# Six graph-convolution and attention layers over 128 graphs of 64 nodes

A Trainium2 kernel in raw Bass, and a series of changes to it. Each change is traced through the code, then its result is given.

The kernel runs six phases over 16 groups of 512 rows: graph layers in phases 0, 1, 3 and 4, attention in phases 2 and 5. In each phase `sweep` walks the groups on Tensor, Scalar, Vector and Pool, and a body finishes group g while it starts F and prepares X, the next two groups; SP loads inputs and stores results through the four-slot x_ring. Each kind of step has its own semaphore, and `Steps.at` turns a group and a step number into the count to wait for, starting from LEAD = 32. The loads of x, z and the adjacency and the stores are counted by `Loads`, each on an even and an odd semaphore. The last group of each phase but the last already starts the next phase's lead group; where the kind changes between graph layers and attention, it does so in a crossing body (to_att, to_gcn).

## The inputs

The reference program's inputs, by name, type and shape:

~~~text
x: float32 [128, 64, 384]
adj: float32 [128, 64, 64]
L0_gnn_W_left: float32 [2, 384, 384]
L0_gnn_W_right: float32 [2, 384, 384]
L0_gnn_W_lin: float32 [2, 384, 384]
L0_gnn_b_lin: float32 [2, 384]
L0_gnn_ln_a: float32 [2, 384]
L0_gnn_ln_b: float32 [2, 384]
L1_gnn_Wq: float32 [384, 384]
L1_gnn_bq: float32 [384]
L1_gnn_Wk: float32 [384, 384]
L1_gnn_bk: float32 [384]
L1_gnn_Wv: float32 [384, 384]
L1_gnn_bv: float32 [384]
L1_gnn_beta: float32 []
L2_gnn_Wl: float32 [2, 384, 384]
L2_gnn_bl: float32 [2, 384]
L2_gnn_Ws: float32 [2, 384, 384]
L2_gnn_bs: float32 [2, 384]
L2_gnn_Wr: float32 [2, 384, 384]
L2_gnn_br: float32 [2, 384]
L2_gnn_ln_w: float32 [2, 384]
L2_gnn_ln_b: float32 [2, 384]
L3_gnn_Wq: float32 [384, 384]
L3_gnn_Wk: float32 [384, 384]
L3_gnn_Wv: float32 [384, 384]
L3_gnn_bv: float32 [384]
L3_gnn_Wo: float32 [384, 384]
L3_gnn_bo: float32 [384]
~~~

## The kernel

This version passes the check below. Parts that the changes do not touch are left out, as marked.

~~~python
import itertools
from contextlib import ExitStack
import numpy as np
import concourse.bass as bass
from concourse import mybir
F32 = mybir.dt.float32
F32R = mybir.dt.float32r
ALU = mybir.AluOpType
ACT = mybir.ActivationFunctionType
AX = mybir.AxisListType
P = 128
S = 64
H = 384
C = H // P
B = 128
T = 4
GT = T * P
NG = B * S // GT
HEADS = 12
HD = H // HEADS
HC = P // HD
PAIRS = HEADS // 2
LOOP = NG // 2 - 1
LEAD = 32
TEMPER = float(np.sqrt(H))
SCALE1 = 1.0 / float(np.sqrt(np.float32(HD)))
SCALE3 = H ** -0.5
UNBIAS = float(np.sqrt(H / (H - 1.0)))
MASKED = -9000000000000000.0
LN_EPS = 1e-5
(V_L0B0, V_L0B1, V_L0A0, V_L0A1, V_L0N0, V_L0N1, V_BQ, V_BK, V_BV, V_BL0, V_BL1, V_BS0, V_BS1, V_BR0, V_BR1,
 V_G0, V_G1, V_N0, V_N1, V_BV3, V_BO3) = range(21)
K_ID, K_SIDE, K_TRI = range(3)
PHASES = [
# ... lines 35 to 46 left out
COLS = [r for ph in PHASES for r in ph["cols"]]
class Group:
    def __init__(self, n, turn, p, lead=False):
        self.n, self.turn, self.p, self.lead = n, turn, p, lead
    def __add__(self, d):
        return Group(self.n, self.turn, self.p + d)
    @property
    def par(self):
        return self.p % 2
    @property
    def index(self):
        return self.turn * 2 + self.p
    @property
    def slot(self):
        return ((self.turn + self.p // 2) % 2) * 2 + self.p % 2
    @property
    def kind(self):
        return PHASES[self.n]["kind"]
    @property
    def third(self):
        return self.kind == "att3"
    @property
    def att(self):
        return self.kind.startswith("att")
    @property
    def norm(self):
        return PHASES[self.n]["norm"]
    @property
    def second(self):
        return PHASES[self.n]["second"]
class Steps:
    def __init__(self, sem):
        self.sem, self.per, self.base = sem, [], [LEAD]
    def at(self, g, k):
        per = self.per[g.n]
        return g.turn * (2 * per) + (g.p * per + k + 1 + self.base[g.n])
# ... lines 83 to 85 left out
class Loads:
    def __init__(self, sems):
        self.sems, self.base = sems, [1]
    def sem(self, g):
        return self.sems[g.par]
    def at(self, g):
        return g.turn * 16 + 16 * (g.p // 2 + 1 + self.base[g.n])
    def add_phase(self, used):
        self.base.append(self.base[-1] + (NG // 2 if used else 0))
def graph_layers(nc, x_in, adj, adj_q, adj_t, w_all, v_all, v_cols, beta, masks, x_mid, z_mid, out):
# ... lines 96 to 100 left out
    with ExitStack() as ctx:
        def sb(name, shape, dt=F32):
            return ctx.enter_context(nc.sbuf_tensor(name, shape, dt))
        def sem(name):
            return ctx.enter_context(nc.semaphore(name))
# ... lines 106 to 118 left out
        WM, HM = C * H, C * (GT + S)
# ... lines 120 to 134 left out
        ROOM = 12352
        room = sb("room", [P, ROOM])
        psum = ctx.enter_context(nc.psum_tensor("psum", [P, 8, 512], F32))
# ... lines 138 to 140 left out
        SMALL_ATT = 4 * C * GT + 2 * HEADS * S + PAIRS * P + 2 * H + 16
        UPPER = SMALL_ATT + 8 * HEADS + 16
        SMALL = UPPER + T * H + 3 * T * S + 2 * T * S
# ... lines 144 to 187 left out
        lin3 = (lin_l, lin_s, lin_r)
        names = ("bn ag ve rstd nb z relu hi lo pp evac_t evac_n s stt mxr absr sub ex sm ri n0 tp pt av o "
                 "olo y xr xb bm bm2 aup alt t1 t2 t3 um nm dd dg dT dT2 cx cc bs ba rp rr vv sq dn rc nbb z1 m1 m2 m3 th mu ninth fs di").split()
        st = {n: Steps(sem(f"{n}_done")) for n in names}
        ld = {n: Loads([sem(f"{n}_even"), sem(f"{n}_odd")]) for n in "x_in z_in adj_in adj_in2 stored".split()}
        settled = sem("settled")
        boot, mask_in, par_in = sem("boot"), sem("mask_in"), sem("par_in")
        col_in, w_split = sem("col_in"), sem("w_split")
        w_in = [sem("w_in_even"), sem("w_in_odd")]
        v_set = sem("v_set")
        blocks_set = sem("blocks_set")
        init_done = sem("init_done")
        A = {n: s.at for n, s in st.items()}
        def done(ins, name):
            return ins.then_inc(st[name].sem, 1)
        def after(eng, name, g, k):
            eng.wait_ge(st[name].sem, A[name](g, k))
        def settle(eng):
            eng.sem_inc(settled, 1)
        def steps_of(ph):
            kind = ph["kind"]
            used = "th hi lo pp evac_n s ex tp " + {
                "gnn": "relu evac_t aup mu t3 dT cx bs ba rp sq dn rc nbb z1 ",
                "gcn": "relu ninth fs um nm dd dg sm di dT cx cc bs ba rp rr vv sq nbb z1 ",
                "att1": "evac_t stt mxr sub ri pt av o xr bm bm2 ",
                "att3": "evac_t stt mxr absr sub sm rc ri n0 pt av o olo y xb xr ",
# ... lines 214 to 226 left out
            if kind == "gcn":
                per["dT"], per["cx"], per["fs"] = 3, 2, 2
            if ph["kind"].startswith("att"):
                per["tp"] = per["pt"] = 2 * T
            return per
        for ph in PHASES:
            for name, per in steps_of(ph).items():
                st[name].add_phase(per)
            for name, loads in ld.items():
                loads.add_phase(bool(ph["norm"]) if name == "z_in" else ph["kind"] == "gnn" if name == "adj_in2" else True)
        def result_of(G):
            return "z1" if PHASES[G.n]["first"] else "xr"
        def sweep(eng, n, body, cross=None):
            with eng.Fori(0, LOOP) as turn:
                for p in (0, 1):
                    g = Group(n, turn, p)
                    body(g, g + 1, g + 2)
            g, h = Group(n, LOOP, 0), Group(n, LOOP, 1)
            if n + 1 == len(PHASES):
                body(g, h, None)
                body(h, None, None)
            else:
                lead = Group(n + 1, 0, 0, lead=True)
                body(g, h, lead)
                (cross or body)(h, lead, lead + 1)
        def rows(G):
            return rows_all[:, 0:5] if G.n % 2 == 0 else rows_all[:, 5:8]
        def w_slot(G, m):
            return (0, 1, 2)[m] if G.n % 2 == 0 else (3, 4, 5, 0)[m]
        def emptied(eng, X, c):
            after(eng, "lo" if X.att else "relu", X, c)
        def bank_of(G, slot):
            return pp[(G.p + 1 + slot) % 2]
# ... lines 260 to 262 left out
        T_SLOT, N_SLOT, H_SLOT = (0, 1, 2, 3, 4, 5), (6, 10, 11, 12), (7, 8, 9)
# ... lines 264 to 269 left out
        G_SLOT, GH_SLOT = (0, 1, 2, 3, 4, 5, 6, 7, 11, 12, 13, 14), (8, 9, 10)
        def par_total(n):
            return 16 * sum(len(p["rows"]) for p in PHASES[:n + 1])
# ... lines 273 to 276 left out
        def _(sp):
            def load_x(g, index):
                src = x_view[0 if g.n < 2 else 1]
                sp.wait_ge(ld["stored"].sem(g), ld["stored"].at(g + -4))
                sp.dma_start(x_ring[:, bass.ds(g.slot, 1)].rearrange("p a t f -> p (a t) f"),
                             src[bass.ds(index, 1)].rearrange("a p t f -> p (a t) f")).then_inc(
                                 ld["x_in"].sem(g), 16)
            def load_z(g, index):
                after(sp, "th", g + -1, C - 1)
                sp.dma_start(z_sb[:], x_view[2][bass.ds(index, 1)].rearrange("a p t f -> p (a t) f")).then_inc(
                    ld["z_in"].sem(g), 16)
            def load_adj(g, index):
                view = adjq_view if g.kind == "gnn" else adjc_view
                sp.dma_start(adjc[:, g.par], view[bass.ds(index, 1)].rearrange(
                    "a p t k -> p (a t) k")).then_inc(ld["adj_in"].sem(g), 16)
                if g.kind == "gnn":
                    sp.dma_start(biasc[:, g.par], adjt_view[bass.ds(index, 1)].rearrange(
                        "a p t q -> p (a t) q")).then_inc(ld["adj_in2"].sem(g), 16)
            def load_w(n, m):
                k = w_total(n - 1) + m
                if k >= 2:
                    sp.wait_ge(w_split, 2 * (k - 1))
                sp.dma_start(w_raw[:, k % 2], w_view[PHASES[n]["mats"][m]]).then_inc(w_in[k % 2], 16)
            def load_rows(n):
                for i, r in enumerate(PHASES[n]["rows"]):
                    sp.dma_start(rows(Group(n, 0, 0))[:, i], v_all[r:r + 1, :].to_broadcast([P, H])).then_inc(par_in, 16)
            def store(g):
                after(sp, result_of(g), g, T - 1)
                dst = x_view[2] if PHASES[g.n]["first"] else x_view[3] if g.n == len(PHASES) - 1 else x_view[1]
                sp.dma_start(dst[bass.ds(g.index, 1)].rearrange("a p t f -> p (a t) f"),
                             x_ring[:, bass.ds(g.slot, 1)].rearrange("p a t f -> p (a t) f")).then_inc(
                                 ld["stored"].sem(g), 16)
            def body(g, X, Z):
                if X and X.norm:
                    load_z(X, X.index)
                store(g)
                if X:
                    load_adj(X, X.index)
                if Z:
                    load_x(Z, Z.index)
            sp.wait_ge(boot, 1)
            sp.dma_start(x_ring[:, 0], x_view[0][0]).then_inc(ld["x_in"].sem(Group(0, 0, 0)), 16)
            sp.dma_start(mask[:], masks.rearrange("m p f -> p m f")).then_inc(mask_in, 16)
            sp.dma_start(beta_sb[:], beta.to_broadcast([P, 1])).then_inc(mask_in, 16)
            load_w(0, 0)
            load_w(0, 1)
            sp.wait_ge(init_done, 1)
            load_x(Group(0, 0, 1), 1)
            load_w(0, 2)
            for i, r in enumerate(COLS):
                sp.dma_start(cols_all[:, i], v_cols[r]).then_inc(col_in, 16)
            load_rows(0)
            for p in (0, 1):
                load_adj(Group(0, 0, p), p)
            for p in (2, 3):
                load_x(Group(0, 0, p), p)
            for n in range(len(PHASES)):
                with sp.Fori(0, LOOP - 1) as turn:
                    for p in (0, 1):
                        g = Group(n, turn, p)
                        body(g, g + 2, g + 4)
                more = n + 1 < len(PHASES)
                for k in range(4):
                    g = Group(n, LOOP - 1 + k // 2, k % 2)
                    nxt = Group(n + 1, 0, k) if more else None
                    if more and k == 0:
                        load_rows(n + 1)
                        load_w(n + 1, 0)
# ... lines 345 to 350 left out
            for par in (0, 1):
                sp.wait_ge(ld["stored"].sems[par], 16 * ld["stored"].base[-1])
        @block.gpsimd
        def _(pool):
            for s in st.values():
                pool.sem_inc(s.sem, LEAD)
            for s in ld.values():
                for q in s.sems:
                    pool.sem_inc(q, 16)
            nc.gpsimd.memset(halfs[:, 0], 0.5).then_inc(boot, 1)
            nc.gpsimd.memset(halfs[:, 1], -0.5).then_inc(init_done, 1)
            pool.wait_ge(init_done, 1)
            pool.wait_ge(mask_in, 32)
            def norm_root(g):
                if g.norm:
                    return
                after(pool, "ve", g, 0)
                after(pool, "z", g, -1)
                done(nc.gpsimd.tensor_tensor(rstd[:], ve[:], halfs[:, 1], ALU.pow), "rstd")
            def n_sides(g):
                pool.wait_ge(ld["adj_in"].sem(g), ld["adj_in"].at(g))
                pool.wait_ge(ld["adj_in2"].sem(g), ld["adj_in2"].at(g))
                after(pool, "mu", g + -1, 0)
                after(pool, "dT", g + -1, 0)
                side = mask[:, K_SIDE].rearrange("p (s k) -> p s k", k=S)
                done(nc.gpsimd.tensor_tensor(sides[:, :, 0], biasc[:, g.par],
                                             side[:, 0].unsqueeze(1).to_broadcast([P, T, S]), ALU.mult), "aup")
                done(nc.gpsimd.tensor_tensor(sides[:, :, 1], adjc[:, g.par],
                                             side[:, 1].unsqueeze(1).to_broadcast([P, T, S]), ALU.mult), "aup")
            def n_keep_d(g):
                after(pool, "ex", g, 0)
                after(pool, "cx", g + -1, 1)
                after(pool, "aup", g, 1)
                done(nc.gpsimd.tensor_tensor(d_k, et, biasc[:, g.par], ALU.mult), "dT")
# ... lines 385 to 388 left out
            def affine(g, t):
                y_t, r = (y4, 1) if g.kind == "gnn" else (y4c, 3)
                after(pool, "z1", g, t)
                done(nc.gpsimd.tensor_tensor(y_t[:, t], y_t[:, t], rows(g)[:, r], ALU.mult), "m1")
                after(pool, "m1", g, t)
                done(nc.gpsimd.tensor_tensor(y_t[:, t], y_t[:, t], rows(g)[:, r + 1], ALU.add), "m2")
# ... lines 395 to 419 left out
            def a_add(g, t):
                x_t = x_ring[:, bass.ds(g.slot, 1), t].rearrange("p a f -> p (a f)")
                if t == 0:
                    pool.wait_ge(ld["x_in"].sem(g), ld["x_in"].at(g))
                    after(pool, "z", g, T - 1)
                if g.third:
# ... lines 426 to 448 left out
            def c_attend(G):
                pool.wait_ge(ld["adj_in"].sem(G), ld["adj_in"].at(G))
                after(pool, "ex", G, T - 1)
                entry = G.lead and G.n == 3
                if not entry:
                    after(pool, "tp", G + -1, 0)
                    after(pool, "sm", G + -1, 0)
                done(nc.gpsimd.tensor_tensor(dm, es, adjc[:, G.par], ALU.mult), "dd")
                after(pool, "dd", G, 0)
                if not entry:
                    after(pool, "di", G + -1, 0)
                eye = mask[:, K_TRI, S:2 * S].unsqueeze(1).to_broadcast([P, T, S])
                done(nc.gpsimd.tensor_tensor(dj, dm, eye, ALU.mult), "dg")
            def c_sigma(g):
                after(pool, "vv", g, 0)
                after(pool, "nbb", g + -1, 0)
                after(pool, "z1", g + -1, T - 1)
                done(nc.gpsimd.tensor_tensor(scl4c, vv4, halfs[:, 1], ALU.pow), "sq")
            def c_body(g, F, X):
                c_sigma(g)
                if F:
                    c_attend(F)
                if X:
                    norm_root(X)
                if g.second:
                    for t in range(T):
                        affine(g, t)
            def to_att(g, F, X):
                (n_sigma if g.kind == "gnn" else c_sigma)(g)
                norm_root(X)
                for t in range(T):
                    affine(g, t)
                a_shift(F, 0)
                a_shift(F, 1)
                a_weigh(F, 0)
            def to_gcn(g, F, X):
# ... lines 485 to 491 left out
                a_add(g, 3)
            first = Group(0, 0, 0)
            norm_root(first)
            norm_root(first + 1)
            nc.gpsimd.memset(lin[:, :, H:H + 1], 1.0).then_inc(blocks_set, 1)
            pool.wait_ge(blocks_set, 1)
            pool.wait_ge(par_in, par_total(0))
            n_sides(first)
            n_keep_d(first)
            nc.gpsimd.memset(v_x[:], 0.0).then_inc(v_set, 1)
            pool.wait_ge(v_set, 1)
            for e in (0, 1):
                nc.gpsimd.memset(v_x[e * S:(e + 1) * S, :, :, :, 2 * HD + e:2 * HD + e + 1], 1.0).then_inc(v_set, 1)
            pool.wait_ge(v_set, 3)
            for n in range(len(PHASES)):
                pool.wait_ge(par_in, par_total(n))
                sweep(pool, n, *((n_body,), (n_body, to_att), (a_body, to_gcn), (c_body,), (c_body, to_att), (a_body,))[n])
        @block.tensor
        def _(pe):
            pe.wait_ge(boot, 1)
            pe.wait_ge(mask_in, 32)
            ident = mask[:, K_ID]
            def split_ready(G, m):
                if G.lead:
                    pe.wait_ge(w_split, 2 * (w_total(G.n - 1) + m + 1))
            def turn(X, c, dst):
                if c == 0:
                    if X.norm:
                        pe.wait_ge(ld["z_in"].sem(X), ld["z_in"].at(X))
                    else:
                        after(pe, "z", X, T - 1)
# ... lines 523 to 618 left out
            def a_part(G, j, X):
# ... lines 620 to 656 left out
                split_ready(G, m)
                dst = bank_of(G, (A3_SLOT if third else A1_SLOT)[j])
                if j < 2 * C:
                    project(G, dst, m, c_out=j % C)
                else:
                    project(G, dst, m, row=(j - 2 * C) * P)
            def a_score(g, t):
                if t == 0:
                    after(pe, "evac_t", g, 2 * C - 1)
                if t == 0 and g.lead and not g.third:
                    pe.wait_ge(st["mu"].sem, st["mu"].base[g.n])
                    pe.wait_ge(st["z1"].sem, st["z1"].base[g.n])
                elif t == 0 and g.lead:
                    pe.wait_ge(st["ex"].sem, st["ex"].base[g.n])
                    pe.wait_ge(st["dT"].sem, st["dT"].base[g.n])
                    pe.wait_ge(st["cc"].sem, st["cc"].base[g.n])
                after(pe, "stt", g, t - 1)
                for c in range(C):
                    for a in (0, 1):
                        own = slice(t * P + a * S, t * P + (a + 1) * S)
                        for j in range(HC):
                            r = slice(j * HD, (j + 1) * HD)
                            mm = nc.tensor.matmul(psum[a * S:(a + 1) * S, 2 + j, c * S:(c + 1) * S],
                                                  q_T[r, g.par, c, own], k_T[r, g.par, c, own],
                                                  start=True, stop=True, skip_group_check=True)
                done(mm, "s")
            def a_turn_p(g, t, half):
                if half == 0:
                    after(pe, "n0" if g.third else "ex", g, t)
# ... lines 686 to 784 left out
            def c_part(G, j, X):
                if j == 0:
                    after(pe, "lo", G, C - 1)
                if j == 3 * T - 1:
                    after(pe, "ninth", G, 0)
                if j < 2:
                    after(pe, "evac_n", G + -1, 10 + j)
                elif j < 8 or j >= 10:
                    after(pe, "evac_n", G, j - 2)
                elif X:
                    emptied(pe, X, j - 7)
                else:
                    after(pe, "evac_n", G, 15 - j)
                m, t = divmod(j, T)
                split_ready(G, m)
                project(G, bank_of(G, G_SLOT[j]), m, row=t * P + (S if m == 2 else 0))
            def c_score(G):
                after(pe, "relu", G, C - 1)
                if G.lead:
                    pe.wait_ge(st["stt"].sem, st["stt"].base[G.n])
                if not (G.lead and G.n == 3):
                    after(pe, "ex", G + -1, T - 1)
                for t in range(T):
                    for c in range(C):
                        for a in (0, 1):
                            hh = h_full[:, G.par, c, t * P + a * S:t * P + (a + 1) * S]
                            mm = nc.tensor.matmul(psum[a * S:(a + 1) * S, 2, t * S:(t + 1) * S], hh, hh,
                                                  start=(c == 0), stop=(c == C - 1))
                done(mm, "s")
# ... lines 814 to 846 left out
            def c_body(g, F, X):
                if F:
                    c_part(F, 0, X)
                c_mix(g)
                if F:
                    c_part(F, 1, X)
                    c_score(F)
                    for j in range(2, 6):
                        c_part(F, j, X)
                    c_turn_d(F)
                    c_part(F, 6, X)
                    c_part(F, 7, X)
                    if X:
                        for c in range(C):
                            c_turn(F, X, c)
                    for j in range(8, 3 * T):
                        c_part(F, j, X)
            def to_att(g, F, X):
                a_part(F, 0, X)
                (n_mix if g.kind == "gnn" else c_mix)(g)
                for j in range(1, 6):
                    a_part(F, j, X)
                a_turn(F, X, 0)
                a_part(F, 6, X)
                a_turn(F, X, 1)
                pe.wait_ge(v_set, 3)
                a_score(F, 0)
                a_part(F, 7, X)
                a_turn(F, X, 2)
                a_part(F, 8, X)
                a_score(F, 1)
                a_part(F, 9, X)
            def to_gcn(g, F, X):
# ... lines 880 to 903 left out
                a_turn_p(g, 3, 1)
                c_part(F, 9, X)
                c_turn_d(F)
                a_mix(g, 3)
                c_part(F, 10, X)
                c_part(F, 11, X)
                pe.wait_ge(st["o"].sem, st["o"].base[F.n])
            lead = Group(0, 0, 0, lead=True)
            for c in range(C):
                if c == 2:
                    emptied(pe, lead, 0)
                turn(lead, c, turn_bank(Group(0, 0, 1), c))
            for j in range(2 * C + 1):
                n_part(lead, j, None)
# ... lines 918 to 925 left out
        def _(act):
            act.wait_ge(boot, 1)
            def cols(G):
                return cols_all[:, COLS.index(PHASES[G.n]["cols"][0]):]
            def normed(g, *ts):
                if g.norm:
                    return
                for t in ts:
                    if t == 0:
                        after(act, "nb", g, 0)
                        after(act, "th", g + -1, C - 1)
                    settle(act)
                    done(nc.scalar.activation(z_sb[:, t], x_ring[:, bass.ds(g.slot, 1), t].rearrange(
                        "p a f -> p (a f)"), ACT.Identity, bias=negb[:, t:t + 1], scale=rstd[:, t:t + 1]), "z")
            def take_h(F, X, c):
                after(act, "th", X, c)
                src = turn_bank(F, c)
                if X.att:
                    done(nc.scalar.activation(h_hi2[X.par][:, c], src, ACT.Relu), "hi")
                elif X.norm:
                    done(nc.scalar.activation(h_full[:, X.par, c], src, ACT.Relu, bias=cols(X)[:, 1, c:c + 1],
                                              scale=cols(X)[:, 0, c:c + 1]), "relu")
                else:
                    done(nc.scalar.activation(h_full[:, X.par, c], src, ACT.Relu), "relu")
# ... lines 950 to 975 left out
            def n_body(g, F, X):
# ... lines 977 to 985 left out
                if X:
                    normed(X, 0, 1, 2)
                keep(5)
                if X:
                    normed(X, 3)
                    for c in range(C):
                        take_h(F, X, c)
                if F:
                    n_exps(F)
            def a_keep(G, j):
                after(act, "pp", G, j)
                if G.lead and j == 0:
                    act.wait_ge(st["cx"].sem, st["cx"].base[G.n])
                m, c = divmod(j, C)
                dst = (k_T, q_T)[m][:, G.par, c]
                src = bank_of(G, (A3_SLOT if G.third else A1_SLOT)[j])
                if G.third:
                    ins = nc.scalar.activation(dst, src, ACT.Identity)
                else:
                    ins = nc.scalar.activation(dst, src, ACT.Identity, bias=cols(G)[:, m, c:c + 1])
                done(ins, "evac_t")
            def a_exps(g, t):
                after(act, "sub", g, t)
                done(nc.scalar.activation(s_sb[:, t % 2], s_sb[:, t % 2], ACT.Exp), "ex")
            def a_keep_p(g, t, half):
                after(act, "tp", g, 2 * t + half)
                after(act, "av", g, t - 1)
                done(nc.scalar.activation(p_T[:, 3 * half:3 * half + 3].rearrange("p i q -> p (i q)"), tp,
                                          ACT.Identity), "pt")
# ... lines 1015 to 1019 left out
            def a_body(g, F, X):
                def turned(j):
                    if F:
                        a_keep(F, j)
# ... lines 1024 to 1058 left out
            def c_exps(G):
                for t in range(T):
                    if t == 0:
                        after(act, "um", G, 0)
                        after(act, "dd", G + -1, 0)
                        after(act, "rp", G + -2, 0)
                    done(nc.scalar.activation(es[:, t], psum[:, 2, t * S:(t + 1) * S], ACT.Exp, scale=1.0 / TEMPER,
                                              bias=nms4[:, G.par, t:t + 1], accum_out=esum4[:, G.par, t:t + 1]), "ex")
            def ninth_graph(G):
                after(act, "lo", G, C - 1)
                nc.scalar.activation(h_hi9[G.par][:, :, GT:], h_hi9[G.par][:, :, 0:S].bitcast(F32), ACT.Identity)
                done(nc.scalar.activation(h_lo9[G.par][:, :, GT:], h_lo9[G.par][:, :, 0:S].bitcast(F32),
                                          ACT.Identity), "ninth")
            def c_body(g, F, X):
                if F:
                    ninth_graph(F)
                    c_exps(F)
                scaled(g, 0, 1, 2, 3)
                if X:
                    normed(X, 0, 1, 2, 3)
                    for c in range(C):
                        take_h(F, X, c)
            def to_att(g, F, X):
                a_keep(F, 0)
                scaled(g, 0, 1)
                a_keep(F, 1)
                scaled(g, 2, 3)
                a_keep(F, 2)
                normed(X, 0)
                a_keep(F, 3)
                normed(X, 1, 2)
                a_keep(F, 4)
                normed(X, 3)
                a_keep(F, 5)
                for c in range(C):
                    take_h(F, X, c)
                a_exps(F, 0)
            def to_gcn(g, F, X):
# ... lines 1097 to 1103 left out
                a_keep_p(g, 1, 1)
                normed(X, 1, 2, 3)
                a_keep_p(g, 2, 0)
                a_exps(g, 3)
                a_keep_p(g, 2, 1)
                c_exps(F)
                for c in range(C):
                    take_h(F, X, c)
                a_keep_p(g, 3, 0)
                a_keep_p(g, 3, 1)
            lead = Group(0, 0, 0, lead=True)
            normed(lead, 0, 1, 2, 3)
            for c in range(C):
                take_h(lead + 1, lead, c)
            for j in range(2 * C):
                n_keep(lead, j)
            normed(lead + 1, 0, 1, 2, 3)
            for c in range(C):
                take_h(lead, lead + 1, c)
            n_exps(lead)
            act.wait_ge(col_in, 16 * len(COLS))
            for n in range(len(PHASES)):
                sweep(act, n, *((n_body,), (n_body, to_att), (a_body, to_gcn), (c_body,), (c_body, to_att), (a_body,))[n])
        @block.vector
        def _(dve):
            dve.wait_ge(boot, 1)
            dve.wait_ge(mask_in, 32)
            def stats_of(g, *halves):
                if g.norm:
                    return
                for half in halves:
                    if half == 0:
                        dve.wait_ge(ld["x_in"].sem(g), ld["x_in"].at(g))
                        after(dve, "ag", g, -1)
                        settle(dve)
                    for t in (2 * half, 2 * half + 1):
                        done(nc.vector.bn_stats(stats[:, t], x_ring[:, bass.ds(g.slot, 1), t].rearrange(
                            "p a f -> p (a f)")), "bn")
                    if half == 1:
                        after(dve, "bn", g, T - 1)
                        after(dve, "nb", g, -1)
                        settle(dve)
                        for t in range(T):
                            done(nc.vector.bn_aggr(mv[:, t], stats[:, t]), "ag")
                        after(dve, "ag", g, T - 1)
                        after(dve, "rstd", g, -1)
                        done(nc.vector.tensor_scalar(ve[:], mv[:, :, 1], LN_EPS, None, ALU.add), "ve")
            def shift_of(g):
                if g.norm:
                    return
                after(dve, "rstd", g, 0)
                after(dve, "z", g, -1)
                done(nc.vector.scalar_tensor_tensor(out=negb[:], in0=mv[:, :, 0], scalar=-1.0, in1=rstd[:],
                                                    op0=ALU.mult, op1=ALU.mult), "nb")
            def split_h(F, X, c):
                hi, lo = h_hi2[X.par][:, c], h_lo2[X.par][:, c]
                if X.att:
                    after(dve, "hi", X, c)
                    done(nc.vector.scalar_tensor_tensor(out=lo, in0=turn_bank(F, c), scalar=0.0, in1=hi.bitcast(F32),
                                                        op0=ALU.max, op1=ALU.subtract), "lo")
                else:
                    src = h_full[:, X.par, c]
                    after(dve, "relu", X, c)
                    done(nc.vector.tensor_copy(hi, src), "hi")
                    after(dve, "hi", X, c)
                    done(nc.vector.tensor_tensor(lo, src, hi.bitcast(F32), ALU.subtract), "lo")
            def split_w(n, *ms):
                for m in ms:
                    k = w_total(n - 1) + m
                    g = Group(n, 0, 0)
                    raw, hi, lo = w_raw[:, k % 2], w_hi[w_slot(g, m)], w_lo[w_slot(g, m)]
                    dve.wait_ge(w_in[k % 2], 16 * (k // 2 + 1))
                    if m == 3:
                        dve.wait_ge(st["pp"].sem, st["pp"].base[n])
                    nc.vector.tensor_copy(hi[:], raw).then_inc(w_split, 1)
                    dve.wait_ge(w_split, 2 * k + 1)
                    nc.vector.tensor_tensor(lo[:], raw, hi[:].bitcast(F32), ALU.subtract).then_inc(w_split, 1)
            def next_w(F, X, *ms):
                if X and X.lead:
                    split_w(X.n, *[m for m in ms if m < 2])
                elif F and F.lead:
                    split_w(F.n, *[m for m in ms if m >= 2 and m < len(PHASES[F.n]["mats"])])
            def add_x(g, *ts):
                for t in ts:
                    if not g.second:
                        return
                    x_t = x_ring[:, bass.ds(g.slot, 1), t].rearrange("p a f -> p (a f)")
                    if t == 0:
                        dve.wait_ge(ld["x_in"].sem(g), ld["x_in"].at(g))
                    after(dve, "m2", g, t)
                    settle(dve)
                    done(nc.vector.scalar_tensor_tensor(out=x_t, in0=(y4 if g.kind == "gnn" else y4c)[:, t], scalar=0.0,
                                                        in1=x_t, op0=ALU.max, op1=ALU.add), "xr")
            def n_nat(G, t):
                if G.lead and t == 0:
                    dve.wait_ge(par_in, par_total(G.n))
                after(dve, "pp", G, 2 * C + t)
                after(dve, "cx", G + -1, 1)
                done(nc.vector.tensor_tensor(lin[:, t, 0:H], bank_of(G, slot_of(2 * C + t))[:, 0:H], rows(G)[:, 0],
                                             ALU.add), "evac_n")
# ... lines 1204 to 1239 left out
                def nat(*ts):
                    for t in ts:
                        if F:
                            n_nat(F, t)
# ... lines 1244 to 1264 left out
            def a_nat(g, t):
                if g.lead and t == 0:
                    dve.wait_ge(par_in, par_total(g.n))
                    dve.wait_ge(v_set, 3)
                after(dve, "pp", g, 2 * C + t)
                after(dve, "av", g + -1, t)
                src = bank_of(g, (A3_SLOT if g.third else A1_SLOT)[2 * C + t])
                for a in (0, 1):
                    for e in (0, 1):
                        own, f = slice(a * S, (a + 1) * S), slice(e * H // 2, (e + 1) * H // 2)
                        ins = nc.vector.tensor_tensor(
                            v_x[e * S:(e + 1) * S, t, a, :, e * HD:(e + 1) * HD],
                            src[own, f].rearrange("p (i d) -> p i d", d=HD),
                            rows(g)[own, 0, f].rearrange("p (i d) -> p i d", d=HD), ALU.add)
                done(ins, "evac_n")
            def a_bias(g):
                if g.third:
                    return
                dve.wait_ge(ld["adj_in"].sem(g), ld["adj_in"].at(g))
                if g.lead:
                    dve.wait_ge(st["dT"].sem, st["dT"].base[g.n])
                after(dve, "bm2", g, -1)
                done(nc.vector.tensor_scalar(biasm[:], adjc[:, g.par], 0.0, MASKED, ALU.is_le, ALU.mult), "bm")
                after(dve, "bm", g, 0)
                done(nc.vector.scalar_tensor_tensor(
                    out=biasc[:, g.par].rearrange("p t k -> p (t k)"),
                    in0=adjc[:, g.par].rearrange("p t k -> p (t k)"), scalar=beta_sb[:, 0:1],
                    in1=biasm[:].rearrange("p t k -> p (t k)"), op0=ALU.mult, op1=ALU.add), "bm2")
                after(dve, "bm2", g, 0)
            def a_soft(g, t):
                b = t % 2
                third = g.third
                if t == 0 and third:
                    dve.wait_ge(ld["adj_in"].sem(g), ld["adj_in"].at(g))
                bias = adjc if third else biasc
                after(dve, "s", g, t)
# ... lines 1301 to 1351 left out
                def nat(t):
                    if F:
                        a_nat(F, t)
# ... lines 1355 to 1390 left out
            def c_nat(G, i):
# ... lines 1392 to 1399 left out
                done(nc.vector.tensor_tensor(lin3[m][:, t], bank_of(G, G_SLOT[i])[:, 0:H], rows(G)[:, m], ALU.add),
                     "evac_n")
            def c_gather(g, k):
                t = (0, 2, 1, 3)[k]
                after(dve, "cx", g, k // 2)
                after(dve, "z1", g + -1, t)
                if g.second:
                    after(dve, "xr", g + -1, t)
                done(nc.vector.scalar_tensor_tensor(out=c4[:, t], in0=lin_s[:, t],
                                                    scalar=diag4[:, g.par, t:t + 1], in1=psum[:, 4 + t, 0:H],
                                                    op0=ALU.mult, op1=ALU.add), "cc")
                after(dve, "cc", g, k)
                if k == 0:
                    after(dve, "ba", g + -1, T - 1)
                done(nc.vector.bn_stats(bstat4c[:, t], c4[:, t]), "bs")
# ... lines 1415 to 1431 left out
            def c_scale(g):
                after(dve, "sq", g, 0)
                after(dve, "z1", g + -1, T - 1)
                done(nc.vector.scalar_tensor_tensor(out=nscl4c, in0=bmv4c[:, :, 0], scalar=-1.0, in1=scl4c,
                                                    op0=ALU.mult, op1=ALU.mult), "nbb")
            def c_top(G):
                after(dve, "s", G, 0)
                after(dve, "um", G + -1, 0)
                done(nc.vector.tensor_reduce(nmax4, psum[:, 2, 0:T * S].rearrange("p (t k) -> p t k", k=S), AX.X,
                                             ALU.max, negate=True), "nm")
                after(dve, "nm", G, 0)
                after(dve, "ex", G + -2, T - 1)
                done(nc.vector.tensor_scalar(nms4[:, G.par], nmax4, 1.0 / TEMPER, None, ALU.mult), "um")
            def c_sums(G):
                after(dve, "dd", G, 0)
                after(dve, "rp", G + -2, 0)
                done(nc.vector.tensor_reduce(dsum4[:, G.par], dm, AX.X, ALU.add), "sm")
                after(dve, "dg", G, 0)
                after(dve, "cc", G + -2, T - 1)
                done(nc.vector.tensor_reduce(diag4[:, G.par], dj, AX.X, ALU.add), "di")
            def c_keep_d(G, side):
                after(dve, "tp", G, 0)
                d_T = psum[:, 3, 0:T * S].rearrange("p (t k) -> p t k", k=S)
                if side == 0:
                    done(nc.vector.tensor_tensor(d_x2[:, 0], d_T, mask[:, K_TRI, 0:S].unsqueeze(1).to_broadcast(
                        [P, T, S]), ALU.mult), "dT")
                    return
                below = mask[:, K_SIDE, S:2 * S].unsqueeze(1).to_broadcast([P, T, S])
                top, low = slice(0, S), slice(S, 2 * S)
                for src, dst in ((top, low), (low, top)):
                    done(nc.vector.tensor_tensor(d_x2[dst, 1], d_T[src], below[src], ALU.mult), "dT")
            def c_body(g, F, X):
                def nat(*js):
                    for j in js:
                        if F:
                            c_nat(F, j)
                def turned(c):
                    if X:
                        split_h(F, X, c)
                if X:
                    stats_of(X, 0)
                nat(0)
                for k in range(T):
                    c_gather(g, k)
                nat(1)
                if F:
                    c_top(F)
                c_variance(g)
                nat(2)
                if X:
                    stats_of(X, 1)
                c_scale(g)
                next_w(F, X, 0, 2)
                nat(3)
                if X:
                    shift_of(X)
                nat(4, 5)
                if F:
                    c_sums(F)
                nat(6)
                if F:
                    c_keep_d(F, 0)
                nat(7)
                if F:
                    c_keep_d(F, 1)
                add_x(g, 0)
                turned(0)
                to_next = X and X.att
                if to_next:
                    turned(1)
                nat(8)
                add_x(g, 1)
                turned(2 if to_next else 1)
                nat(9)
                add_x(g, 2)
                if not to_next:
                    turned(2)
                nat(10)
                add_x(g, 3)
                next_w(F, X, 1)
                nat(11)
            def to_att(g, F, X):
                stats_of(X, 0)
                if g.kind == "gnn":
                    n_context(g)
                    stats_of(X, 1)
                    n_scale(g)
                else:
# ... lines 1520 to 1540 left out
            def to_gcn(g, F, X):
                def nat(*js):
                    for j in js:
                        c_nat(F, j)
# ... lines 1545 to 1569 left out
                c_keep_d(F, 1)
                a_keep_o(g, 3)
                nat(10, 11)
            lead = Group(0, 0, 0, lead=True)
            stats_of(lead, 0, 1)
            shift_of(lead)
            stats_of(lead + 1, 0, 1)
            split_w(0, 0)
            for c in range(C):
                split_h(lead + 1, lead, c)
            shift_of(lead + 1)
            split_w(0, 1, 2)
            n_nat(lead, 0)
            n_scores(lead)
            for c in range(C):
                split_h(lead, lead + 1, c)
            for t in (1, 2, 3):
# ... lines 1587 to 1596 left out
def kernel(**inputs):
# ... lines 1598 to 1630 left out
    args = [nc.dram_tensor(k, v.shape, _mybir.dt.from_np(v.dtype), kind="ExternalInput").ap()
            for k, v in arrays.items()]
    args += [nc.dram_tensor(k, (B * S, H), _mybir.dt.float32, kind="Internal").ap() for k in ("x_mid", "z_mid")]
    args.append(nc.dram_tensor("out_0", (B * S, H), _mybir.dt.float32, kind="ExternalOutput").ap())
# ... lines 1635 to 1638 left out
~~~

## The check

Each version is built for the chip and then run in the instruction-level simulator with its race detector on. The run must end, and the outputs must be finite and agree with the reference within bounds. A version can fail by a data race (a PSUM bank conflict among them), a semaphore race, a deadlock, NaN or inf, wrong values, a read of memory that it has not written, or a refusal by the build. The simulator fills memory that was never written with NaN and refuses most reads of bytes that still belong to an earlier tile.

## Change 1, to the kernel above

~~~diff
--- before.py
+++ after.py
@@ -1496,16 +1496,12 @@
                     c_keep_d(F, 1)
                 add_x(g, 0)
                 turned(0)
-                to_next = X and X.att
-                if to_next:
-                    turned(1)
                 nat(8)
                 add_x(g, 1)
-                turned(2 if to_next else 1)
+                turned(1)
                 nat(9)
                 add_x(g, 2)
-                if not to_next:
-                    turned(2)
+                turned(2)
                 nat(10)
                 add_x(g, 3)
                 next_w(F, X, 1)
~~~

The change gives Vector's c_body one order of split_h calls for every X, placing turned(1) after nat(8) and turned(2) after nat(9). Two things are to be checked: whether the "pp" counts that nat(8) and nat(9) await can be reached when emptied makes c_part wait on "lo" of an att X, and whether the order for other X still satisfies its waits.

Take the last turn of phase 4: sweep calls body(g, h, lead) with F = Group(4, 7, 1) and X = Group(5, 0, 0), an att group. Tensor's c_part(F, 8, X) takes the `elif X:` branch and runs `emptied(pe, X, j - 7)` with chunk 1, which for an att X is a wait on "lo". Vector's split_h raises one "lo" per chunk.

On Vector, turned(0) supplies the first of three "lo" counts, and the next line is nat(8), which waits for "pp" of part 8. That "pp" needs c_part(F, 8, X), which needs the second "lo". The second "lo" comes from turned(1), now behind nat(8) in the same queue. Vector waits for Tensor and Tensor for Vector. nat(9) and turned(2) hold the same fault for chunk 2 but are never reached.

For a gcn X, emptied waits on "relu", which Scalar's take_h raises without split_h; without X, c_part waits on "evac_n" of parts 7 and 6. Those orders can be met; the att X stops the machine.

Verdict: it deadlocks.

Result: the version deadlocked.

~~~text
DeadlockException: Deadlock detected!
simulate(): machine quiescent with 40 timeline(s) still parked — deadlock:
  core 0 I-13182: parked on SemWait { wait: SyncWait { sync_type: semaphore, id: 109, ant_name: Some("pp_done"), wait_mode: sem_ge_imm, wait_value: Some(893), wait_reg: None }, receive_overhead_ns: 11 }
  core 0 I-1750: parked on SemWait { wait: SyncWait { sync_type: semaphore, id: 148, ant_name: Some("vv_done"), wait_mode: sem_ge_imm, wait_value: Some(64), wait_reg: None }, receive_overhead_ns: 8 }
  core 0 I-6664: parked on DeviceAcquire { device: Engine { engine: PE, component: WAIT_STAGE }, role: OTHER, parts: DeviceParts { mask: 65535, mode: 0 } }
[cut]
~~~

## Change 2, to the kernel above

~~~diff
--- before.py
+++ after.py
@@ -456,7 +456,7 @@
                 done(nc.gpsimd.tensor_tensor(dm, es, adjc[:, G.par], ALU.mult), "dd")
                 after(pool, "dd", G, 0)
                 if not entry:
-                    after(pool, "di", G + -1, 0)
+                    after(pool, "ri", G + -1, 0)
                 eye = mask[:, K_TRI, S:2 * S].unsqueeze(1).to_broadcast([P, T, S])
                 done(nc.gpsimd.tensor_tensor(dj, dm, eye, ALU.mult), "dg")
             def c_sigma(g):
~~~

The change makes Pool's c_attend wait on "ri" of the previous group instead of "di" before it writes dj. Two things are to be checked: whether the write of dj is ordered after c_sums has reduced the previous group's dj into diag4, and whether "ri" reaches, during the gcn phases, the count that Steps.at returns for that group.

On Vector, c_sums reduces dj into diag4, and that instruction raises "di". Pool's c_attend overwrites dj in its second tensor_tensor, and the wait ahead of it now names "ri". The direct edge from the reduction to the overwrite is dropped, but the two stay ordered through the wait on "ex" at the head of c_attend: Scalar's c_exps waits for "um", which Vector's c_top raises behind that reduction.

In steps_of the gcn entry lists "di" and not "ri"; "ri" stands under att1 and att3. With 0 steps per group, Steps.at(g, 0) in phase 3 is base + 1, one more than everything counted through phase 2, and the next phase that adds to "ri" is 5. The entry group skips the wait. In the first c_body of phase 3, F = Group(3, 0, 1) meets it, and Pool stops.

norm_root(X) stands behind that wait, so "rstd" never comes and Vector holds in shift_of(X), ahead of nat(4, 5). Tensor's c_part(F, 6, X) then lacks "evac_n" of part 4, and Scalar's normed(X) lacks "nb". No engine can reach phase 5, whose count Pool needs.

Verdict: it deadlocks.

Result: the version deadlocked.

~~~text
DeadlockException: Deadlock detected!
simulate(): machine quiescent with 24 timeline(s) still parked — deadlock:
  core 0 I-12064: parked on SemWait { wait: SyncWait { sync_type: semaphore, id: 103, ant_name: Some("rstd_done"), wait_mode: sem_ge_reg, wait_value: None, wait_reg: Some("DVE_tmp_12061") }, receive_overhead_ns: 11 }
  core 0 I-14086: parked on SemWait { wait: SyncWait { sync_type: semaphore, id: 153, ant_name: Some("z1_done"), wait_mode: sem_ge_reg, wait_value: None, wait_reg: Some("SP_tmp_560") }, receive_overhead_ns: 0 }
  core 0 I-1526: parked on SemWait { wait: SyncWait { sync_type: semaphore, id: 119, ant_name: Some("ri_done"), wait_mode: sem_ge_imm, wait_value: Some(97), wait_reg: None }, receive_overhead_ns: 35 }
[cut]
~~~

## Change 3, to the kernel above

~~~diff
--- before.py
+++ after.py
@@ -663,13 +663,10 @@
             def a_score(g, t):
                 if t == 0:
                     after(pe, "evac_t", g, 2 * C - 1)
-                if t == 0 and g.lead and not g.third:
-                    pe.wait_ge(st["mu"].sem, st["mu"].base[g.n])
-                    pe.wait_ge(st["z1"].sem, st["z1"].base[g.n])
-                elif t == 0 and g.lead:
-                    pe.wait_ge(st["ex"].sem, st["ex"].base[g.n])
-                    pe.wait_ge(st["dT"].sem, st["dT"].base[g.n])
-                    pe.wait_ge(st["cc"].sem, st["cc"].base[g.n])
+                if g.lead:
+                    for name in ("mu", "z1") if g.n == 2 else ("ex", "dT", "cc"):
+                        if t == 0:
+                            after(pe, name, g, -1)
                 after(pe, "stt", g, t - 1)
                 for c in range(C):
                     for a in (0, 1):
@@ -801,7 +798,7 @@
             def c_score(G):
                 after(pe, "relu", G, C - 1)
                 if G.lead:
-                    pe.wait_ge(st["stt"].sem, st["stt"].base[G.n])
+                    after(pe, "stt", G, -1)
                 if not (G.lead and G.n == 3):
                     after(pe, "ex", G + -1, T - 1)
                 for t in range(T):
~~~

The change rewrites the lead-group waits in a_score and c_score as after(pe, name, g, -1), choosing a_score's names by g.n == 2. Two things are to be checked: whether Steps.at(g, -1) equals base[g.n] for every group whose lead is set, and whether g.n == 2 selects "mu" and "z1" for exactly the lead groups that are not third.

lead is set where sweep builds `Group(n + 1, 0, 0, lead=True)` and where an engine builds Group(0, 0, 0, lead=True); `Group.__add__` builds its result without it. Every lead group thus has turn 0 and p 0, and Steps.at(g, -1) is 0 * (2 * per) + (0 * per - 1 + 1 + base[g.n]) = base[g.n], whatever per is. after issues eng.wait_ge on the same semaphore with that number. In c_score the lead groups are those of phases 3 and 4, and "stt" gets the same count at the same point.

The table of sweeps has a_body at positions 2 and 5, so a_score meets lead groups of phases 2 and 5. "mu" is listed for gnn, the kind that n_body works through in phases 0 and 1; "cc" is listed for gcn, worked through in phases 3 and 4. The lead that is not third is therefore phase 2's and the third one is phase 5's. The test on t keeps the waits at t == 0, between the "evac_t" and "stt" waits, so the same counts are awaited.

Verdict: it passes the check.

Result: the version passed the check.

## Change 4, to the kernel above

~~~diff
--- before.py
+++ after.py
@@ -907,7 +907,7 @@
                 a_mix(g, 3)
                 c_part(F, 10, X)
                 c_part(F, 11, X)
-                pe.wait_ge(st["o"].sem, st["o"].base[F.n])
+                after(pe, "o", F, -1)
             lead = Group(0, 0, 0, lead=True)
             for c in range(C):
                 if c == 2:
@@ -995,7 +995,7 @@
             def a_keep(G, j):
                 after(act, "pp", G, j)
                 if G.lead and j == 0:
-                    act.wait_ge(st["cx"].sem, st["cx"].base[G.n])
+                    after(act, "cx", G, -1)
                 m, c = divmod(j, C)
                 dst = (k_T, q_T)[m][:, G.par, c]
                 src = bank_of(G, (A3_SLOT if G.third else A1_SLOT)[j])
~~~

The change replaces two waits on a phase's base count, for "o" in Tensor's to_gcn and "cx" in Scalar's a_keep, with after at step -1. Two things are to be checked: whether the F that to_gcn receives has turn and p for which Steps.at(F, -1) equals st["o"].base[F.n], and whether a_keep's guard admits only groups for which the same equality holds for "cx".

sweep closes every phase but the last with `(cross or body)(h, lead, lead + 1)`, and to_gcn is the cross of phase 2. Its F is therefore `Group(n + 1, 0, 0, lead=True)` with n + 1 = 3. Steps.at(F, -1) is 0 * (2 * per) + (0 * per - 1 + 1 + base[3]), which is base[3] for any per. after issues eng.wait_ge on st["o"].sem with that number, at the same point behind c_part(F, 11, X). base[3] counts LEAD and phases 0 to 2, so no "o" step of phase 3 is asked for.

a_keep's guard is `G.lead and j == 0`. `Group.__add__` returns a group without lead, so lead + 1, g + 1 and g + 2 do not pass it. Those that pass are the lead groups of phases 2 and 5, which to_att hands over as F, and both have turn 0 and p 0. For them the formula gives base[2] or base[5] of "cx", a count closed by the graph phase just ending. Semaphore, number and position of both waits are unchanged.

Verdict: it passes the check.

Result: the version passed the check.

## Change 5, to the kernel above

~~~diff
--- before.py
+++ after.py
@@ -1174,7 +1174,7 @@
                     raw, hi, lo = w_raw[:, k % 2], w_hi[w_slot(g, m)], w_lo[w_slot(g, m)]
                     dve.wait_ge(w_in[k % 2], 16 * (k // 2 + 1))
                     if m == 3:
-                        dve.wait_ge(st["pp"].sem, st["pp"].base[n])
+                        after(dve, "pp", g, -1)
                     nc.vector.tensor_copy(hi[:], raw).then_inc(w_split, 1)
                     dve.wait_ge(w_split, 2 * k + 1)
                     nc.vector.tensor_tensor(lo[:], raw, hi[:].bitcast(F32), ALU.subtract).then_inc(w_split, 1)
@@ -1282,7 +1282,7 @@
                     return
                 dve.wait_ge(ld["adj_in"].sem(g), ld["adj_in"].at(g))
                 if g.lead:
-                    dve.wait_ge(st["dT"].sem, st["dT"].base[g.n])
+                    after(dve, "dT", g, -1)
                 after(dve, "bm2", g, -1)
                 done(nc.vector.tensor_scalar(biasm[:], adjc[:, g.par], 0.0, MASKED, ALU.is_le, ALU.mult), "bm")
                 after(dve, "bm", g, 0)
~~~

The change replaces two Vector waits on a phase's base count, for "pp" in split_w and "dT" in a_bias, with after at step -1. Two things are to be checked: whether Steps.at(g, -1) equals st["pp"].base[n] for the Group(n, 0, 0) that split_w builds, and whether every g with lead set in a_bias has turn and p that give st["dT"].base[g.n].

split_w builds `g = Group(n, 0, 0)`, so turn and p are 0 and Steps.at(g, -1) is 0 * (2 * per) + (0 * per - 1 + 1 + base[n]) = base[n]. lead plays no part in that sum. The even tuple in w_slot has three entries, so m == 3 belongs to an odd n, where `(3, 4, 5, 0)[m]` is slot 0. The wait therefore still holds the overwrite of w_hi[0] and w_lo[0] until every "pp" counted before phase n has come, on the same semaphore and with the same number.

In a_bias the return under `if g.third:` comes first, and the guard is `if g.lead:`. lead is set only on groups built with turn 0 and p 0, and `Group.__add__` drops it, so the group that reaches the line gives base[g.n] of "dT". That count covers the n_keep_d instructions of the gnn phases, which read biasc on Pool, before a_bias writes biasc. The wait keeps its place ahead of the "bm2" wait, and the overwrite keeps its order.

Verdict: it passes the check.

Result: the version passed the check.
